# A change to a kernel

A Trainium2 kernel in raw Bass. Each change is traced through the code before it is run; then its result is given, and at the end why.

## The inputs

From the reference program:

~~~python
kernel_name = 'mk_metaformer_d1_conv_nhwc256_r4_6f48cd'
~~~

The reference program's inputs, by name, type and shape:

~~~text
x: float32 [2, 128, 16, 64]
L0_conv_t_norm: float32 [6, 64]
L0_conv_t_Win: float32 [6, 64, 296]
L0_conv_t_cw: float32 [6, 4, 160]
L0_conv_t_cb: float32 [6, 160]
L0_conv_t_dtb: float32 [6, 8]
L0_conv_t_Alog: float32 [6, 8]
L0_conv_t_D: float32 [6, 8]
L0_conv_t_gn: float32 [6, 128]
L0_conv_t_Wout: float32 [6, 128, 64]
L0_conv_b_norm: float32 [6, 64]
L0_conv_b_Win: float32 [6, 64, 296]
L0_conv_b_cw: float32 [6, 4, 160]
L0_conv_b_cb: float32 [6, 160]
L0_conv_b_dtb: float32 [6, 8]
L0_conv_b_Alog: float32 [6, 8]
L0_conv_b_D: float32 [6, 8]
L0_conv_b_gn: float32 [6, 128]
L0_conv_b_Wout: float32 [6, 128, 64]
L0_ffn_gate_w: float32 [64, 16]
L0_ffn_gate_b: float32 [16]
L0_ffn_w1: float32 [16, 64, 128]
L0_ffn_w2: float32 [16, 64, 128]
L0_ffn_w3: float32 [16, 128, 64]
~~~

## The kernel

This version passes the check below. Parts that the changes do not touch are left out, as marked.

~~~python
from contextlib import ExitStack
import concourse.bass as bass
from concourse import mybir
ALU = mybir.AluOpType
ACT = mybir.ActivationFunctionType
AX = mybir.AxisListType
F32 = mybir.dt.float32
BF16 = mybir.dt.bfloat16
P = 128
QUAD = 32
HALF = 64
NBATCH = 2
C = 64
T = 128
BANDS = 16
TOK = T * BANDS
# ... lines 17 to 19 left out
NPAIR = 8
DIN = 128
NST = 16
HEADS = 8
HD = DIN // HEADS
DCONV = 4
PADW = DCONV - 1
CONVD = DIN + 2 * NST
PROJ = 2 * DIN + 2 * NST + HEADS
E = 16
HID = 128
NPART = 3
FAR = -30000.0
CK = 512
NCK = TOK // CK
NJ = NBATCH * HALF // 8
R_TGT = NPART * HEADS
R_HIGH = QUAD
R_SEQ = R_HIGH + NPART * HEADS
R_TOK = HALF
LL, LH, HH = range(3)
# ... lines 41 to 43 left out
def pass_of(k):
    return k // NBATCH
def kind(k):
    return pass_of(k) % 2
class Turns:
# ... lines 49 to 58 left out
    def one(self, name, n, c=0):
        if n < NBLOCK:
            self.take(name, n, c)
    def two(self, name, n, c=0):
        if n < NBLOCK:
            self.take(name, n, c, 0)
            self.take(name, n, c, 1)
    def four(self, name, n):
        if n < NBLOCK:
            for j in range(4):
                self.take(name, n, j)
def ring_turns():
# ... lines 71 to 86 stand in the diff
    for k in range(NBLOCK):
        n = k + 1
        t.seg(k, 2)
        t.seg(k, 3)
        t.seg(k, 4)
        t.one("mean", n, 1)
        t.seg(k, 5)
        t.two("dt", n)
        t.seg(k, 6)
        t.one("dt_turned", n)
# ... lines 97 to 109 left out
def build(nc, a, out):
    with ExitStack() as ctx:
        def sb(name, shape, dt=F32):
            return ctx.enter_context(nc.sbuf_tensor(name, shape, dt))
        def sem(name):
            return ctx.enter_context(nc.semaphore(name))
# ... lines 116 to 122 left out
        ident = sb("ident", [P, P])
        identb = sb("identb", [P, P], BF16)
        tri = [sb("tri_time", [P, P]), sb("tri_bands", [P, P])]
# ... lines 126 to 128 left out
        eps6 = sb("eps6", [P, 1])
        eps5 = sb("eps5", [P, 1])
        rtmpl = sb("rtmpl", [P, 3, HEADS, HALF], BF16)
        rseq = sb("rseq", [P, HEADS, HALF], BF16)
        tok1h = sb("tok1h", [P, P], BF16)
        win = [sb(f"win{u}", [P, PROJ]) for u in range(2)]
        cw = [sb(f"cw{u}", [P, DCONV, CONVD]) for u in range(2)]
        wt = [sb(f"wt{u}", [P, DCONV, CONVD]) for u in range(2)]
        wdt = [sb(f"wdt{u}", [P, QUAD]) for u in range(2)]
# ... lines 138 to 140 left out
        N_COL, CBX_COL, CBC_COL, D_COL, GN_COL = range(5)
        head = [sb(f"head{u}", [P, 2, HEADS]) for u in range(2)]
        x_t = sb("x_t", [P, TOK])
        x_b = sb("x_b", [P, TOK])
        x_in = sb("x_in", [P, NJ, 2, C])
        h_t = sb("h_t", [P, 8, PADW + T])
        h_b = sb("h_b", [P, HALF, PADW + BANDS])
# ... lines 148 to 151 left out
        bc = [sb(f"bc{u}", [P, CK]) for u in range(2)]
# ... lines 153 to 160 left out
        parts = [sb(f"parts{s}", [P, NPAIR, HALF], BF16) for s in range(2)]
        lt = sb("lt", [P, 2, 2, NPAIR, HALF], BF16)
        rt = sb("rt", [P, 3, HEADS, NPAIR, HALF], BF16)
        em = sb("em", [P, EM_SLOTS, HEADS, 3 * HALF])
        gs = [sb(f"gs{u}", [P, NPAIR, 3 * HALF]) for u in range(2)]
        xdt = [sb(f"xdt{u}", [P, 2 * HEADS, 2, 2 * HD]) for u in range(2)]
        yt = [sb(f"yt{u}", [P, 4 * T]) for u in range(2)]
        yg = [sb(f"yg{u}", [P, 2, 2 * T]) for u in range(2)]
        ysq = [sb(f"ysq{u}", [P, 2, 2 * T]) for u in range(2)]
        rr = [sb(f"rr{u}", [P, 2 * T]) for u in range(2)]
# ... lines 171 to 177 stand in the diff
        s_wp = sem("weights_prepared")
        s_wstep = sem("weight_step")
        s_ea = sem("exp_a_log")
        s_ln1, s_tp, s_x0 = sem("norm_step"), sem("norm_transposed"), sem("x0_ready")
        s_full = [sem(f"ring{i}_filled") for i in range(RING)]
        s_read = [sem(f"ring{i}_read") for i in range(RING)]
        s_xsq, s_ms, s_lnx, s_rstd, s_h = (sem(n) for n in (
            "x_squared", "x_mean_square", "x_log", "rstd_ready", "h_ready"))
        s_pdt, s_pdone = sem("dt_projected"), sem("block_projected")
        s_dtf, s_dtv, s_dtn, s_dte, s_dtl, s_dt, s_dta = (sem(n) for n in (
            "dt_copied", "dt_biased", "dt_minus_abs", "dt_exp", "dt_log1p", "dt_ready", "dta_ready"))
        s_cum, s_hi, s_rest, s_mid, s_lo, s_lt = (sem(n) for n in (
            "cum_done", "cum_hi", "cum_rest", "cum_mid", "cum_lo", "cum_rows_ready"))
        s_xs, s_bc, s_zs = sem("xs_ready"), sem("bc_ready"), sem("zs_ready")
        s_cm = sem("c_rows_placed")
        s_cross = sem("residual_crossed")
        s_rt = sem("target_rows_placed")
        s_gram = sem("gram_copied")
        s_xt, s_xdt, s_w, s_y, s_yf, s_yg, s_ysq = (sem(n) for n in (
            "x_turned", "xdt_ready", "weighed", "y_ready", "y_bank_read", "y_gated", "y_squared"))
        s_o, s_lnr, s_r, s_on, s_x = (sem(n) for n in ("o_ready", "log_var", "r_ready", "o_normed", "x_updated"))
        sq = zs[0]
        x2 = xs[0]
# ... lines 201 to 223 left out
        LN_STEPS = 8
        s_out = sem("out_stored")
        s_ew = sem("expert_weights_loaded")
        s_bt2, s_x1, s_gate, s_mix, s_prob = (sem(n) for n in (
            "conv_transposed", "x1_ready", "gate_ready", "mix_step", "prob_exp"))
        s_sel, s_gt, s_gc = (sem(n) for n in ("selectors_made", "mix_transposed", "mix_rows_copied"))
        s_xm, s_h1, s_h2, s_gb, s_sil, s_hid, s_eo, s_oc2, s_ot, s_acc = (sem(n) for n in (
            "x_weighted", "h1_ready", "h2_ready", "mix_spread", "silu_done", "hidden_ready", "expert_out",
# ... lines 232 to 238 stand in the diff
            return t[:, TOK // 2 * (n % 2):TOK // 2 * (n % 2 + 1)]
        def x_chunk(n, c):
            if kind(n) == 0:
                return of_batch(x_t, n)[:, CK * c:CK * (c + 1)].rearrange("p (v t) -> p v t", v=4)
# ... lines 243 to 251 left out
        def conv_in(n, half, k, first, count):
            rows = slice(HALF * half, HALF * (half + 1))
# ... lines 254 to 276 left out
        def in_couple(k, ap):
            if kind(k) == 0:
                return ap.rearrange("p (u a t) -> p u a t", u=2, a=2)
            return ap.rearrange("p (t v) -> p t v", v=BANDS)
        def token_rows(dram, b, half, first, count):
            return dram[b].rearrange("t v c -> (t v) c").rearrange("(j p) c -> p j c", p=P)[
                :, 8 * half + first:8 * half + first + count, :]
        def rt_dmas(n):
            return 2 * len(BLOCKS[kind(n)])
        def rt_count(n):
            return 16 * sum(rt_dmas(m) for m in range(n + 1))
# ... lines 288 to 296 stand in the diff
                    kw = {"allow_slow_non_contiguous": True} if slow else {}
                    sp.dma_start(dst, src, **kw).then_inc(s_wld[u], 16)
                if g >= 2:
                    sp.wait_ge(s_wp, g - 1)
                    sp.wait_ge(s_yg, 4 * 2 * (g - 1))
                    sp.wait_ge(s_o, 4 * 2 * (g - 1))
                for d in range(2):
                    rows = slice(HALF * d, HALF * (d + 1))
                    load(win[u][rows, :], a[f"{nm}_Win"][l])
                    load(col[u][rows, N_COL:N_COL + 1], a[f"{nm}_norm"][l].rearrange("(c o) -> c o", o=1), True)
                load(cw[u][:], a[f"{nm}_cw"][l].partition_broadcast(P))
                load(col[u][:, CBX_COL:CBX_COL + 1], a[f"{nm}_cb"][l, 0:DIN].rearrange("(c o) -> c o", o=1), True)
                for j in range(4):
                    load(col[u][QUAD * j:QUAD * (j + 1), CBC_COL:CBC_COL + 1],
                         a[f"{nm}_cb"][l, DIN:CONVD].rearrange("(c o) -> c o", o=1), True)
                for h in range(HEADS):
# ... lines 313 to 317 left out
                load(head[u][:, 1, :], a[f"{nm}_Alog"][l].partition_broadcast(P))
            def cross(n):
# ... lines 320 to 326 stand in the diff
                            of_batch(x_b, n)[HALF * th:HALF * (th + 1)].rearrange(
                                "p (a v t) -> p a v t", a=2, v=8)[:, vh],
                            of_batch(x_t, n)[HALF * vh:HALF * (vh + 1)].rearrange(
                                "p (v h t) -> p v h t", v=8, h=2)[:, :, th, :]).then_inc(s_cross, 16)
            def c_rows(n):
                sp.wait_ge(s_bc, 2 * (n + 1))
                if n >= 2:
                    sp.wait_ge(s_gram, 4 * (n - 1))
                sp.dma_start(cm[n % 2][0:P - NST, :], bc[n % 2][NST:P, :]).then_inc(s_cm, 16)
            def target_rows(n):
                sp.wait_ge(s_lt, 2 * n + 2)
                if n >= 1:
                    q, count = turn["seg", n - 1, NPAIR - 1, HH]
                    sp.wait_ge(s_full[q], count + 1)
                for blk in BLOCKS[kind(n)]:
                    rows = slice(0, R_TGT) if blk == LL else slice(R_HIGH, R_HIGH + R_TGT)
                    for ab in range(2):
                        sp.dma_start(
# ... lines 345 to 355 stand in the diff
                if k % 2 == 0 and k >= 2 and pass_of(k) + 1 < NPASS:
                    weights_in(pass_of(k) + 1)
                if n < NBLOCK:
                    if kind(n) == 0:
                        cross(n)
                    c_rows(n)
                    target_rows(n)
            sp.wait_ge(s_x, 4 * NBLOCK)
            sp.wait_ge(s_yg, 4 * NBLOCK)
            sp.wait_ge(s_xt, 4 * NBLOCK)
            for b in range(2):
                rows = slice(C * b, C * b + C)
                sp.dma_start(w1s[rows], a["w1"].rearrange("e c h -> c e h")).then_inc(s_ew, 16)
                sp.dma_start(w2s[rows], a["w2"].rearrange("e c h -> c e h")).then_inc(s_ew, 16)
                sp.dma_start(gate_w[rows, b, :], a["gate_w"]).then_inc(s_ew, 16)
            sp.dma_start(w3s[:], a["w3"].rearrange("e h c -> h e c")).then_inc(s_ew, 16)
            sp.dma_start(gate_b[:], a["gate_b"].partition_broadcast(P)).then_inc(s_ew, 16)
            for q in range(NCK):
                sp.wait_ge(s_acc, q + 1)
# ... lines 375 to 377 left out
            sp.wait_ge(s_out, 16 * 2 * NCK)
        @block.gpsimd
        def _(pool):
            made = [0]
            def const(ins):
                made[0] += 1
                ins.then_inc(s_const, 1)
                pool.wait_ge(s_const, made[0])
            def select(ap, pattern, base, mult, op, fill):
                const(pool.affine_select(out=ap, in_=ap, compare_op=op, fill=fill, base=base, pattern=pattern,
                                         channel_multiplier=mult))
            const(pool.memset(eps6[:], 1e-6))
            const(pool.memset(eps5[:], 1e-5))
            const(pool.memset(mean64[:], 0.0))
            for b in range(2):
                const(pool.memset(mean64[C * b:C * b + C, C * b:C * b + C], 1.0 / C))
            const(pool.memset(ident[:], 0.0))
            select(ident[:], [[-1, P]], 0, 1, ALU.not_equal, 1.0)
# ... lines 396 to 415 stand in the diff
                def step(ins):
                    steps[0] += 1
                    ins.then_inc(s_wstep, 1)
                    pool.wait_ge(s_wstep, steps[0])
                pool.wait_ge(s_wld[u], 16 * N_WLD * (g // 2 + 1))
                if g >= 2:
# ... lines 422 to 453 stand in the diff
            seqv = rseq[R_HIGH:R_TOK].rearrange("p h (q v) -> p h q v", q=4)
            const(pool.memset(rseq[R_HIGH:R_TOK], FAR))
            select(seqv, [[0, HEADS], [-1, 4], [0, BANDS]], -q0, 1, ALU.not_equal, 0.0)
            select(seqv, [[0, HEADS], [0, 4], [0, BANDS]], -q0, 1, ALU.is_ge, 0.0)
            select(seqv, [[0, HEADS], [0, 4], [0, BANDS]], q0 + 3, -1, ALU.is_ge, 0.0)
            for blk in (LL, HH):
                const(pool.tensor_tensor(out=rtmpl[R_HIGH:R_TOK, blk], in0=rtmpl[R_HIGH:R_TOK, blk],
                                         in1=rseq[R_HIGH:R_TOK], op=ALU.add))
# ... lines 462 to 471 stand in the diff
                pool.wait_ge(s_yg, m + 1)
                if m >= 2:
                    pool.wait_ge(s_o, m - 1)
                pool.tensor_tensor(out=ysq[c % 2][:], in0=yg[c % 2][:], in1=yg[c % 2][:], op=ALU.mult
                                   ).then_inc(s_ysq, 1)
            def add_x(k, c):
# ... lines 478 to 480 left out
                pool.tensor_tensor(out=couple_to(k, c), in0=in_couple(k, on[c % 2][:]), in1=couple_from(k, c),
                                   op=ALU.add).then_inc(s_x, 1)
# ... lines 483 to 503 left out
            for r in range(NPART):
                v = target[0][QUAD * r:QUAD * (r + 1)].rearrange("p e (b c) -> p e b c", b=2)
                selector(pool.affine_select(out=v, in_=v, compare_op=ALU.not_equal, fill=1.0, base=0,
                                            pattern=[[-1, E], [-E, 2], [0, C]], channel_multiplier=1))
# ... lines 508 to 521 stand in the diff
                    pe.wait_ge(s_read[q], count)
                return ring[q][:]
            def filled(ins, *key):
                ins.then_inc(s_full[turn[key][0]], 1)
            def mean(n, c):
                pe.wait_ge(s_xsq, 2 * n + c + 1)
                o = take("mean", n, c)
                filled(pe.matmul(o, mean64[:], xsq[:, c, :], start=True, stop=True), "mean", n, c)
            def project_dt(n):
                u = pass_of(n) % 2
                pe.wait_ge(s_h, 2 * n + 2)
                pe.wait_ge(s_wp, pass_of(n) + 1)
                o = [take("dt", n, 0, half) for half in range(2)]
                for j in range(4):
                    for half in range(2):
                        rows = slice(HALF * half, HALF * (half + 1))
# ... lines 538 to 559 left out
            def turn_parts(n):
                pe.wait_ge(s_lo, n + 1)
                o = take("parts", n, 0).bitcast(BF16)
                for i in range(NPAIR):
                    tr = pe.transpose(o[0:HALF, P * i:P * (i + 1)], parts[kind(n)][:, i, :], identb[:])
                filled(tr, "parts", n, 0)
            def project_x(n, c):
                u = pass_of(n) % 2
                o = [take("x", n, c, half) for half in range(2)]
                for k in range(DCONV):
                    for half in range(2):
                        rows = slice(HALF * half, HALF * (half + 1))
# ... lines 572 to 575 left out
            def project_z(n, c):
                u = pass_of(n) % 2
                o = [take("z", n, c, half) for half in range(2)]
                for half in range(2):
                    rows = slice(HALF * half, HALF * (half + 1))
# ... lines 581 to 586 left out
            def project_bc(n):
                u = pass_of(n) % 2
                o = [take("bc", n, 0, half) for half in range(2)]
                for k in range(DCONV):
                    for j in range(4):
                        for half in range(2):
                            rows = slice(HALF * half, HALF * (half + 1))
                            mm = pe.matmul(o[half][QUAD * j:QUAD * (j + 1), 0:2 * T], wt[u][rows, k, DIN:CONVD],
                                           conv_in(n, half, k, 2 * j, 2), start=(k == 0), stop=(k == DCONV - 1))
                            if k == DCONV - 1 and j == 3:
                                filled(mm, "bc", n, 0, half)
            def gram(n):
# ... lines 599 to 601 left out
                for u in range(2):
                    at = (wide + HALF) * u
                    for half in range(2):
                        lo, hi = (0, wide) if half == 0 else (wide, wide + HALF)
                        for ab in range(2):
                            for j in range(4):
                                rows = slice(QUAD * j, QUAD * j + NST)
# ... lines 609 to 632 left out
            def mix_states(k, i):
# ... lines 634 to 640 left out
                at = T * (i % 2)
                for first in (0, 1):
                    lo, hi = (0, wide) if first == 0 else (wide, wide + HALF)
                    to = at + (HALF if first else 0)
                    for r in range(2):
                        for q in range(HEADS // 2):
                            for ab in range(2):
                                rows = slice(HALF * ab, HALF * (ab + 1))
# ... lines 649 to 663 left out
                                   out_half(k, ysq[c % 2][:], half), start=True, stop=True)
                mm.then_inc(s_o, 1)
# ... lines 666 to 683 stand in the diff
            decays(0, 1)
            for k in range(NBLOCK):
# ... lines 686 to 727 left out
                if n + 1 < NBLOCK:
                    mean(n + 1, 0)
                if more:
                    turn_x(n, 0)
                    decays(n, 0)
                    decays(n, 1)
# ... lines 734 to 743 stand in the diff
                    pe.wait_ge(s_x0, NCK + j // 4 + 1)
                mm = pe.matmul(bank[4][:, 2 * E * j:2 * E * (j + 1)], x2[:, P * j:P * j + P],
# ... lines 746 to 748 left out
            for i in range(2):
                ptb = bank[6 + i][:].bitcast(BF16)
                for k in range(NJ // 2):
                    t = pe.transpose(ptb[0:NPART * QUAD, P * k:P * (k + 1)], mparts[:, NJ // 2 * i + k, :], identb[:])
                t.then_inc(s_gt, 1)
            pe.wait_ge(s_gc, 2)
            pe.wait_ge(s_sel, 1 + NPART)
# ... lines 756 to 761 left out
            def experts_in(k):
                e, cols = k % E, slice(CK * (k // E), CK * (k // E) + CK)
                for b in range(2):
                    rows = slice(C * b, C * b + C)
                    if k:
                        pe.wait_ge(s_sil, 2 * k - 1 + b)
                    pe.matmul(bank[2 * b][:], w1s[rows, e, :], x2[rows, cols], start=True, stop=True).then_inc(s_h1, 1)
                pe.wait_ge(s_xm, k + 1)
                for b in range(2):
                    rows = slice(C * b, C * b + C)
# ... lines 772 to 793 left out
            for k in range(NCK * E):
# ... lines 795 to 797 left out
                if k + 2 < NCK * E:
# ... lines 799 to 801 left out
            expert_out(NCK * E - 1)
            sum_to_tokens(NCK - 1)
# ... lines 804 to 815 stand in the diff
            def filled(*key):
                q, count = turn[key]
# ... lines 818 to 820 left out
                ins.then_inc(s_read[turn[key][0]], 1)
            def square_x(n, c):
# ... lines 823 to 829 stand in the diff
                act.activation(in_chunk(n, xsq[:, c, :]), x_chunk(n, c), ACT.Square).then_inc(s_xsq, 1)
            def rstd_of(n, c):
                o = filled("mean", n, c)
                if n >= 1:
                    act.wait_ge(s_h, 2 * (n - 1) + c + 1)
                act.activation(rstd[:, c, :], o, ACT.Ln, bias=eps6[:]).then_inc(s_read[turn["mean", n, c][0]], 1)
                act.wait_ge(s_read[turn["mean", n, c][0]], turn["mean", n, c][1] + 1)
                act.activation(rstd[:, c, :], rstd[:, c, :], ACT.Exp, scale=-0.5).then_inc(s_rstd, 1)
            def copy_dt(n):
                for half in range(2):
                    o = filled("dt", n, 0, half)
                    if n >= 1 and half == 0:
                        q, count = turn["dt_turned", n - 1, 0]
                        act.wait_ge(s_full[q], count + 1)
                    act.activation(by_half(dtf[:], half, 0, 2), in_half(o[:, 0:2 * T]), ACT.Copy
                                   ).then_inc(s_read[turn["dt", n, 0, half][0]], 1)
                q, count = turn["dt", n, 0, 1]
                act.wait_ge(s_read[q], count + 1)
                act.nop().then_inc(s_dtf, 2)
            def softplus(n):
                act.wait_ge(s_dtn, n + 1)
                act.activation(dte[:], dtn[:], ACT.Exp).then_inc(s_dte, 1)
                act.wait_ge(s_dte, n + 1)
                act.activation(dte[:], dte[:], ACT.Ln, bias=1.0).then_inc(s_dtl, 1)
            def exp_a(g):
                u = g % 2
                act.wait_ge(s_wld[u], 16 * N_WLD * (g // 2 + 1))
                act.activation(head[u][:, 1, :], head[u][:, 1, :], ACT.Exp).then_inc(s_ea, 1)
# ... lines 858 to 865 left out
            def inverse_root(k, c):
# ... lines 867 to 870 left out
                act.activation(rr[c % 2][:], oss[:, 2 * T:4 * T], ACT.Ln, bias=eps6[:], scale=1.0 / DIN).then_inc(s_lnr, 1)
                act.wait_ge(s_lnr, m + 1)
                act.activation(rr[c % 2][:], rr[c % 2][:], ACT.Exp, scale=-0.5).then_inc(s_r, 1)
            def silu_x(n, c):
# ... lines 875 to 878 left out
                for half in range(2):
                    o = filled("x", n, c, half)
                    emptied(act.activation(by_half(xs[n % 2][:], half, 4 * c, 4), in_half(o), ACT.Silu,
                                           bias=col[u][:, CBX_COL:CBX_COL + 1]), "x", n, c, half)
# ... lines 883 to 894 left out
            def silu_bc(n):
                u = pass_of(n) % 2
                if n >= 2:
                    act.wait_ge(s_cm, 16 * (n - 1))
                for half in range(2):
                    o = filled("bc", n, 0, half)
                    emptied(act.activation(by_half(bc[n % 2][:], half, 0, 2), in_half(o[:, 0:2 * T]), ACT.Silu,
                                           bias=col[u][:, CBC_COL:CBC_COL + 1]), "bc", n, 0, half)
                q, count = turn["bc", n, 0, 1]
                act.wait_ge(s_read[q], count + 1)
                act.nop().then_inc(s_bc, 2)
            def copy_gram(n):
                w = HALF * len(BLOCKS[kind(n)])
                for j in range(4):
                    o = filled("gram", n, j)
                    if n >= 2:
                        act.wait_ge(s_w, NPAIR * (n - 2) + 2 * j + 2)
# ... lines 912 to 915 left out
                    act.nop().then_inc(s_gram, 1)
            square_x(0, 0)
# ... lines 918 to 936 stand in the diff
            for k in range(NBLOCK):
                n = k + 1
# ... lines 939 to 943 left out
                if more:
                    square_x(n, 1)
# ... lines 946 to 968 left out
                if k % 2 == 0 and k >= 2 and pass_of(k) + 1 < NPASS:
                    exp_a(pass_of(k) + 1)
# ... lines 971 to 973 left out
                if n + 1 < NBLOCK:
                    rstd_of(n + 1, 0)
                if more:
# ... lines 977 to 983 stand in the diff
            act.wait_ge(s_x0, 2 * NCK)
            act.wait_ge(s_gt, 1)
            act.activation(cum_t[0:NPART * QUAD, 0:NJ // 2, :].rearrange("p j t -> p (j t)"),
                           bank[6][:].bitcast(BF16)[0:NPART * QUAD, :], ACT.Copy).then_inc(s_gc, 1)
            def copy_sum(q):
# ... lines 989 to 991 left out
                act.activation(moe, bank[6][:], ACT.Copy).then_inc(s_oc2, 1)
            for k in range(NCK * E):
                for b in range(2):
# ... lines 995 to 997 left out
                    act.activation(sil[k % 2][b], bank[2 * b][:], ACT.Silu).then_inc(s_sil, 1)
                if k % E == 0 and k:
                    copy_sum(k // E - 1)
            copy_sum(NCK - 1)
        @block.vector
        def _(dve):
# ... lines 1004 to 1028 stand in the diff
                return ring[q][:]
            def h_of(n, c):
                dve.wait_ge(s_rstd, 2 * n + c + 1)
                if n >= 1:
                    dve.wait_ge(s_pdone, n)
                dve.tensor_tensor(h_chunk(n, c), x_chunk(n, c), in_chunk(n, rstd[:, c, :]), ALU.mult).then_inc(s_h, 1)
# ... lines 1035 to 1044 stand in the diff
                                      [P, 4, 4, HEADS]), ALU.add).then_inc(s_read[turn["dt_turned", n, 0][0]], 1)
                q, count = turn["dt_turned", n, 0]
                dve.wait_ge(s_read[q], count + 1)
                dve.scalar_tensor_tensor(out=dtn[:], in0=dtv[:], scalar=-1.0, in1=dtv[:], op0=ALU.mult,
                                         op1=ALU.min).then_inc(s_dtn, 1)
# ... lines 1050 to 1055 stand in the diff
                if n >= 1:
                    q, count = turn["cum", n - 1, 0]
                    dve.wait_ge(s_full[q], count + 1)
                dve.tensor_tensor(dta[:].rearrange("p (i h) -> p i h", h=HEADS),
                                  dt[n % 2][:].rearrange("p (i h) -> p i h", h=HEADS),
                                  head[u][:, 1, :].rearrange("p (o h) -> p o h", o=1).to_broadcast([P, 16, HEADS]),
                                  ALU.mult).then_inc(s_dta, 1)
            def split_cum(n):
                o = filled("cum", n, 0)[:, 0:P].rearrange("p (i a h) -> p i a h", a=2, h=HEADS)
                if n >= 1:
                    q, count = turn["parts", n - 1, 0]
                    dve.wait_ge(s_full[q], count + 1)
                pv = parts[kind(n)][:].rearrange("p i (a q) -> p i a q", a=2)
                def part(r):
                    return pv[:, :, :, HEADS * r:HEADS * (r + 1)]
                r4 = rest[:].rearrange("p (i a h) -> p i a h", a=2, h=HEADS)
                dve.tensor_copy(part(0), o).then_inc(s_hi, 1)
                dve.wait_ge(s_hi, n + 1)
                dve.tensor_tensor(r4, o, part(0), ALU.subtract).then_inc(s_read[turn["cum", n, 0][0]], 1)
                q, count = turn["cum", n, 0]
                dve.wait_ge(s_read[q], count + 1)
                dve.tensor_copy(part(1), r4).then_inc(s_mid, 1)
                dve.wait_ge(s_mid, n + 1)
                dve.tensor_tensor(part(2), r4, part(1), ALU.subtract).then_inc(s_lo, 1)
            def rows_of_cum(n):
                o = filled("parts", n, 0).bitcast(BF16)
                if n >= 2:
                    q, count = turn["seg", n - 2, NPAIR - 1, HH]
                    dve.wait_ge(s_full[q], count + 1)
                    dve.wait_ge(s_rt, rt_count(n - 2))
                for u in range(2):
                    dve.tensor_copy(lt[0:HALF, n % 2, :, 4 * u:4 * u + 4, :].rearrange("p a i t -> p i a t"),
                                    o[0:HALF, CK * u:CK * (u + 1)].rearrange("p (i a t) -> p i a t", i=4, a=2)
                                    ).then_inc(s_lt, 1)
                dve.wait_ge(s_lt, 2 * n + 2)
                dve.nop().then_inc(s_read[turn["parts", n, 0][0]], 1)
            def x_dt(n, c):
# ... lines 1093 to 1097 left out
                dve.tensor_tensor(v, xtb[:].rearrange("p (k r d) -> p k r d", r=2, d=HD),
                                  dt[n % 2][:, 32 * c:32 * (c + 1)].rearrange("p (k r o) -> p k r o", r=2, o=1)
                                  .to_broadcast([P, 2 * HEADS, 2, HD]), ALU.mult).then_inc(s_xdt, 1)
            def weigh(n, i):
# ... lines 1102 to 1107 left out
                dve.tensor_tensor(e, e, gs[n % 2][:, i:i + 1, 0:wide].to_broadcast([P, HEADS, wide]),
                                  ALU.mult).then_inc(s_w, 1)
            def add_skip(k, c):
                m = 4 * k + c
                dve.wait_ge(s_y, 2 * m + 2)
                for ab in range(2):
                    ins = dve.scalar_tensor_tensor(
# ... lines 1115 to 1118 left out
            def gate_y(k, c):
# ... lines 1120 to 1125 left out
                dve.tensor_tensor(yg[c % 2][:].rearrange("p u t -> p (u t)"), yt[c % 2][:],
                                  zs[k % 2][:, 4 * T * c:4 * T * (c + 1)], ALU.mult).then_inc(s_yg, 1)
            def norm_out(k, c):
                m = 4 * k + c
                dve.wait_ge(s_r, m + 1)
                if m >= 2:
                    dve.wait_ge(s_x, m - 1)
# ... lines 1133 to 1157 stand in the diff
                x_dt(k, 1)
                if k:
                    norm_out(k - 1, 3)
# ... lines 1161 to 1185 left out
                if more:
                    rows_of_cum(n)
# ... lines 1188 to 1193 left out
            for c in range(NCK):
                dve.wait_ge(s_bt2, c + 1)
# ... lines 1196 to 1203 stand in the diff
                ins.then_inc(s_mix, 1)
                dve.wait_ge(s_mix, made2[0])
            def over_e(t):
                return t[:].rearrange("p (t o) -> p t o", o=1).to_broadcast([P, NT2, E])
            dve.wait_ge(s_gate, 1)
            mixed(dve.tensor_tensor(prob, bank[4][:].rearrange("p (t e) -> p t e", e=E),
                                    gate_b[:].rearrange("p (o e) -> p o e", o=1).to_broadcast([P, NT2, E]), ALU.add))
            mixed(dve.tensor_reduce(top[0][:], prob, AX.X, ALU.max))
            mixed(dve.tensor_tensor(prob, prob, over_e(top[0]), ALU.subtract))
# ... lines 1213 to 1242 left out
            dve.tensor_copy(cum_t[0:NPART * QUAD, NJ // 2:, :].rearrange("p j t -> p (j t)"),
                            bank[7][:].bitcast(BF16)[0:NPART * QUAD, :]).then_inc(s_gc, 1)
            def add_sum(q):
                dve.wait_ge(s_ot, q + 1)
                v = x_in[:, 4 * q:4 * q + 4, :, :].rearrange("p j b c -> p (j b c)")
                dve.tensor_tensor(v, bank[7][:], v, ALU.add).then_inc(s_acc, 1)
            def weigh_x(k):
# ... lines 1250 to 1252 left out
                dve.tensor_tensor(xm[k % 2], x2[:, CK * (k // E):CK * (k // E) + CK], bank[4 + k % 2][:],
                                  ALU.mult).then_inc(s_xm, 1)
            weigh_x(0)
            for k in range(NCK * E):
                if k + 1 < NCK * E:
                    weigh_x(k + 1)
                for b in range(2):
# ... lines 1260 to 1263 left out
                    dve.tensor_tensor(hidden[k % 2][b], sil[k % 2][b], bank[2 * b + 1][:], ALU.mult).then_inc(s_hid, 1)
# ... lines 1265 to 1286 left out
~~~

## The check

Each version is built for the chip and then run in the instruction-level simulator with its race detector on. The run must end, and the outputs must be finite and agree with the reference within bounds. A version can fail by a data race, a semaphore race, a deadlock, NaN or inf, wrong values, a read of memory that it has not written, or a refusal by the build. The simulator fills memory that was never written with NaN and refuses most reads of bytes that still belong to an earlier tile.

## Change 1, to the kernel above

~~~diff
--- before.py
+++ after.py
@@ -71,16 +71,16 @@
     t = Turns()
     t.one("mean", 0, 0)
     t.one("mean", 0, 1)
-    t.one("mean", 1, 0)
     t.two("dt", 0)
     t.one("dt_turned", 0)
+    t.two("bc", 0)
     t.one("cum", 0)
     t.two("x", 0, 0)
-    t.two("bc", 0)
+    t.one("parts", 0)
     t.two("x", 0, 1)
-    t.one("parts", 0)
     t.two("z", 0, 0)
     t.two("z", 0, 1)
+    t.one("mean", 1, 0)
     t.four("gram", 0)
     t.seg(0, 0)
     t.seg(0, 1)
@@ -171,7 +171,7 @@
         on = [sb(f"on{u}", [P, 2 * T]) for u in range(2)]
         stat = sb("stat", [P, NJ * 2])
         stat2 = sb("stat2", [P, NJ * 2])
-        s_ld = sem("x_loaded")
+        s_ld = [sem(f"x{b}_loaded") for b in range(NBATCH)]
         s_const = sem("constants_made")
         s_rep = sem("constants_copied")
         s_wld = [sem(f"weights{u}_loaded") for u in range(2)]
@@ -232,7 +232,7 @@
             "sum_copied", "sum_transposed", "accumulated"))
         bank = ring + [xtb, ybank[:, 0, :], ybank[:, 1, :], oss]
         N_FIRST = 7
-        n_const = [0] * 4
+        n_const = [0] * 5
         N_WLD = 22
         names = ("t", "b")
         def of_batch(t, n):
@@ -288,9 +288,9 @@
         block = ctx.enter_context(nc.Block())
         @block.sync
         def _(sp):
-            for b in range(NBATCH):
+            def x_load(b):
                 for half in range(2):
-                    sp.dma_start(x_in[:, 8 * b:8 * (b + 1), half, :], token_rows(a["x"], b, half, 0, 8)).then_inc(s_ld, 16)
+                    sp.dma_start(x_in[:, 8 * b:8 * (b + 1), half, :], token_rows(a["x"], b, half, 0, 8)).then_inc(s_ld[b], 16)
             def weights_in(g):
                 l, nm, u = g // 2, names[g % 2], g % 2
                 def load(dst, src, slow=False):
@@ -320,7 +320,7 @@
                 if n >= 2:
                     sp.wait_ge(s_x, 4 * (n - 1))
                 else:
-                    sp.wait_ge(s_x0, NCK)
+                    sp.wait_ge(s_x0, 2 * (n + 1))
                 for vh in range(2):
                     for th in range(2):
                         sp.dma_start(
@@ -345,11 +345,13 @@
                             rt[R_TGT + NPART * ab:R_TGT + NPART * (ab + 1), blk, :, :, :].rearrange(
                                 "r h i t -> r h (i t)"),
                             lt[rows, n % 2, ab, :, :].rearrange("k i t -> k (i t)")).then_inc(s_rt, 16)
+            x_load(0)
             weights_in(0)
+            x_load(1)
             weights_in(1)
             cross(0)
+            c_rows(0)
             sp.wait_ge(s_rep, 12)
-            c_rows(0)
             target_rows(0)
             for k in range(NBLOCK):
                 n = k + 1
@@ -396,20 +398,30 @@
             assert made[0] == N_FIRST
             const(pool.tensor_copy(identb[:], ident[:]))
             const(pool.memset(h_t[:], 0.0))
-            const(pool.memset(h_b[:], 0.0))
             for u in range(2):
                 const(pool.memset(wdt[u][:], 0.0))
-            for s in range(2):
-                const(pool.memset(tri[s][:], -1.0))
-                select(tri[s][:], [[1, P]], 0, -1, ALU.is_ge, 0.0)
+            const(pool.memset(tri[0][:], -1.0))
+            select(tri[0][:], [[1, P]], 0, -1, ALU.is_ge, 0.0)
             const(pool.memset(tri[0][0:HALF, HALF:P], 0.0))
-            select(tri[1][:].rearrange("p (a v) -> p a v", v=BANDS), [[-BANDS, P // BANDS], [0, BANDS]], 0, 1,
-                   ALU.is_ge, 0.0)
             const(pool.memset(lows[:], 0.0))
             for b in range(2):
                 const(pool.memset(lows[HALF * b:HALF * (b + 1), HALF * b:HALF * (b + 1)], -1.0))
             const(pool.memset(ones64[:], 1.0))
             n_const[0] = made[0]
+            def parts_ones(s):
+                const(pool.memset(parts[s][:], 0.0))
+                for ab in range(2):
+                    rows = slice(HALF * ab, HALF * (ab + 1))
+                    const(pool.memset(parts[s][rows, :, R_TGT + NPART * ab:R_TGT + NPART * (ab + 1)], 1.0))
+            parts_ones(0)
+            const(pool.memset(tok1h[:], 0.0))
+            select(tok1h[R_TOK:P].rearrange("p (a t) -> p a t", a=2), [[0, 2], [-1, HALF]], 0, 1, ALU.not_equal, 1.0)
+            n_const[1] = made[0]
+            const(pool.memset(rtmpl[:], 0.0))
+            for r in range(NPART):
+                select(rtmpl[0:R_TGT, LL], [[-1, HEADS], [0, HALF]], -HEADS * r, 1, ALU.not_equal, -1.0)
+                select(rtmpl[0:R_TGT, LH], [[-1, HEADS], [0, HALF]], -HEADS * r, 1, ALU.not_equal, -1.0)
+                select(rtmpl[R_HIGH:R_HIGH + R_TGT, HH], [[-1, HEADS], [0, HALF]], -HEADS * r, 1, ALU.not_equal, -1.0)
             steps = [0]
             def weights_made(g):
                 u = g % 2
@@ -422,32 +434,14 @@
                     pool.wait_ge(s_pdone, 2 * (g - 1))
                 step(pool.tensor_tensor(out=win[u][:], in0=win[u][:], in1=col[u][:, N_COL:N_COL + 1].to_broadcast(
                     [P, PROJ]), op=ALU.mult))
+                step(pool.tensor_copy(wdt[u][:, 0:HEADS], win[u][:, DIN + CONVD:PROJ]))
                 step(pool.tensor_tensor(
                     out=wt[u][:], in0=cw[u][:],
                     in1=win[u][:, DIN:DIN + CONVD].rearrange("p (o n) -> p o n", o=1).to_broadcast([P, DCONV, CONVD]),
                     op=ALU.mult))
-                step(pool.tensor_copy(wdt[u][:, 0:HEADS], win[u][:, DIN + CONVD:PROJ]))
                 pool.tensor_tensor(out=wo[u][:], in0=wo_raw[u][:], in1=col[u][:, GN_COL:GN_COL + 1].to_broadcast(
                     [P, C]), op=ALU.mult).then_inc(s_wp, 1)
-            for s in range(2):
-                const(pool.memset(parts[s][:], 0.0))
-                for ab in range(2):
-                    rows = slice(HALF * ab, HALF * (ab + 1))
-                    const(pool.memset(parts[s][rows, :, R_TGT + NPART * ab:R_TGT + NPART * (ab + 1)], 1.0))
-            for ab in range(2):
-                v = parts[1][HALF * ab:HALF * (ab + 1), :, R_SEQ:R_SEQ + 4]
-                const(pool.memset(v, 1.0))
-                select(v, [[0, NPAIR], [-BANDS, 4]], 0, 1, ALU.is_ge, 0.0)
-                select(v, [[0, NPAIR], [BANDS, 4]], BANDS - 1, -1, ALU.is_ge, 0.0)
-            n_const[1] = made[0]
             weights_made(0)
-            const(pool.memset(tok1h[:], 0.0))
-            select(tok1h[R_TOK:P].rearrange("p (a t) -> p a t", a=2), [[0, 2], [-1, HALF]], 0, 1, ALU.not_equal, 1.0)
-            const(pool.memset(rtmpl[:], 0.0))
-            for r in range(NPART):
-                select(rtmpl[0:R_TGT, LL], [[-1, HEADS], [0, HALF]], -HEADS * r, 1, ALU.not_equal, -1.0)
-                select(rtmpl[0:R_TGT, LH], [[-1, HEADS], [0, HALF]], -HEADS * r, 1, ALU.not_equal, -1.0)
-                select(rtmpl[R_HIGH:R_HIGH + R_TGT, HH], [[-1, HEADS], [0, HALF]], -HEADS * r, 1, ALU.not_equal, -1.0)
             for blk in (LL, HH):
                 select(rtmpl[R_TOK:P, blk], [[0, HEADS], [1, HALF]], 0, -1, ALU.is_ge, FAR)
             q0 = R_SEQ - R_HIGH
@@ -462,10 +456,22 @@
             n_const[2] = made[0]
             for u in range(2):
                 const(pool.memset(xdt[u][:], 0.0))
+            n_const[3] = made[0]
+            const(pool.memset(h_b[:], 0.0))
+            const(pool.memset(tri[1][:], -1.0))
+            select(tri[1][:], [[1, P]], 0, -1, ALU.is_ge, 0.0)
+            select(tri[1][:].rearrange("p (a v) -> p a v", v=BANDS), [[-BANDS, P // BANDS], [0, BANDS]], 0, 1,
+                   ALU.is_ge, 0.0)
+            parts_ones(1)
+            for ab in range(2):
+                v = parts[1][HALF * ab:HALF * (ab + 1), :, R_SEQ:R_SEQ + 4]
+                const(pool.memset(v, 1.0))
+                select(v, [[0, NPAIR], [-BANDS, 4]], 0, 1, ALU.is_ge, 0.0)
+                select(v, [[0, NPAIR], [BANDS, 4]], BANDS - 1, -1, ALU.is_ge, 0.0)
             const(pool.memset(gate_w[:], 0.0))
             const(pool.iota(rank[:], pattern=[[-1, E]], base=E, channel_multiplier=0,
                             allow_small_or_imprecise_dtypes=True))
-            n_const[3] = made[0]
+            n_const[4] = made[0]
             weights_made(1)
             def square_y(k, c):
                 m = 4 * k + c
@@ -508,14 +514,13 @@
         @block.tensor
         def _(pe):
             pe.wait_ge(s_const, N_FIRST)
-            def to_features(done, tiles):
-                for j in range(NJ):
-                    t = pe.transpose(bank[j // 4][:, P * (j % 4):P * (j % 4) + P], tiles(j), ident[:])
+            def to_features(done, tiles, b, into):
+                for j in range(NJ // 2):
+                    t = pe.transpose(bank[into + j // 4][:, P * (j % 4):P * (j % 4) + P], tiles(NJ // 2 * b + j), ident[:])
                     if j % 4 == 3:
                         t.then_inc(done, 1)
             pe.wait_ge(s_ln1, LN_STEPS)
-            to_features(s_tp, lambda j: sq[:, P * j:P * j + P])
-            pe.wait_ge(s_x0, NCK)
+            to_features(s_tp, lambda j: sq[:, P * j:P * j + P], 0, 4)
             def take(*key):
                 q, count = turn[key]
                 if count:
@@ -666,18 +671,20 @@
             pe.wait_ge(s_const, n_const[0])
             mean(0, 0)
             mean(0, 1)
-            mean(1, 0)
             project_dt(0)
             turn_dt(0)
+            project_bc(0)
             sum_dt(0)
             project_x(0, 0)
-            project_bc(0)
+            pe.wait_ge(s_ln1, 2 * LN_STEPS)
+            to_features(s_tp, lambda j: sq[:, P * j:P * j + P], 1, 6)
+            turn_parts(0)
             project_x(0, 1)
-            pe.wait_ge(s_const, n_const[1])
-            turn_parts(0)
             project_z(0, 0)
             project_z(0, 1)
+            mean(1, 0)
             gram(0)
+            pe.wait_ge(s_x0, NCK)
             turn_x(0, 0)
             pe.wait_ge(s_rep, 12)
             decays(0, 0)
@@ -734,10 +741,12 @@
             project_out(NBLOCK - 1, 3)
             pe.wait_ge(s_x, 4 * NBLOCK)
             pe.wait_ge(s_on, 4 * NBLOCK)
-            to_features(s_bt2, lambda j: x_t[:, P * j:P * j + P])
+            for b in range(2):
+                to_features(s_bt2, lambda j: x_t[:, P * j:P * j + P], b, 2 * b)
             pe.wait_ge(s_x1, NCK)
-            pe.wait_ge(s_ln1, 2 * LN_STEPS)
-            to_features(s_tp, lambda j: sq[:, P * j:P * j + P])
+            for b in range(2):
+                pe.wait_ge(s_ln1, (3 + b) * LN_STEPS)
+                to_features(s_tp, lambda j: sq[:, P * j:P * j + P], b, 2 * b)
             pe.wait_ge(s_ew, 16 * 8)
             for j in range(NJ):
                 if j % 4 == 0:
@@ -804,12 +813,14 @@
         @block.scalar
         def _(act):
             def norm_scalar(k, eps):
+                tok = slice(TOK // 2 * (k % 2), TOK // 2 * (k % 2 + 1))
+                at = slice(NJ * (k % 2), NJ * (k % 2 + 1))
                 act.wait_ge(s_ln1, LN_STEPS * k + 3)
-                act.activation(x2[:], sq[:], ACT.Square).then_inc(s_ln1, 1)
+                act.activation(x2[:, tok], sq[:, tok], ACT.Square).then_inc(s_ln1, 1)
                 act.wait_ge(s_ln1, LN_STEPS * k + 5)
-                act.activation(stat2[:], stat2[:], ACT.Ln, bias=eps[:], scale=1.0 / C).then_inc(s_ln1, 1)
+                act.activation(stat2[:, at], stat2[:, at], ACT.Ln, bias=eps[:], scale=1.0 / C).then_inc(s_ln1, 1)
                 act.wait_ge(s_ln1, LN_STEPS * k + 6)
-                act.activation(stat2[:], stat2[:], ACT.Exp, scale=-0.5).then_inc(s_ln1, 1)
+                act.activation(stat2[:, at], stat2[:, at], ACT.Exp, scale=-0.5).then_inc(s_ln1, 1)
             act.preload_act_table_set("natural_log_exp_and_others")
             act.wait_ge(s_const, N_FIRST)
             norm_scalar(0, eps6)
@@ -823,7 +834,7 @@
                 if n >= 2:
                     act.wait_ge(s_x, 4 * (n - 2) + 2 * c + 2)
                 else:
-                    act.wait_ge(s_x0, NCK)
+                    act.wait_ge(s_x0, 2 * (n + 1))
                 if n >= 1:
                     q, count = turn["mean", n - 1, c]
                     act.wait_ge(s_full[q], count + 1)
@@ -918,19 +929,20 @@
             square_x(0, 1)
             rstd_of(0, 0)
             rstd_of(0, 1)
-            square_x(1, 0)
+            norm_scalar(1, eps6)
+            copy_dt(0)
             exp_a(0)
-            exp_a(1)
-            rstd_of(1, 0)
-            copy_dt(0)
             softplus(0)
             act.preload_act_table_set("silu_and_others")
+            silu_bc(0)
             silu_x(0, 0)
-            silu_bc(0)
+            square_x(1, 0)
             silu_x(0, 1)
             silu_z(0, 0)
             silu_z(0, 1)
             act.preload_act_table_set("natural_log_exp_and_others")
+            rstd_of(1, 0)
+            exp_a(1)
             copy_gram(0)
             exps(0, 0)
             exps(0, 1)
@@ -977,7 +989,8 @@
                     exps(n, 0)
                     exps(n, 1)
             inverse_root(NBLOCK - 1, 3)
-            norm_scalar(1, eps5)
+            norm_scalar(2, eps5)
+            norm_scalar(3, eps5)
             act.wait_ge(s_mix, 3)
             act.activation(prob, prob, ACT.Exp).then_inc(s_prob, 1)
             act.preload_act_table_set("silu_and_others")
@@ -1004,25 +1017,36 @@
             tm = sq[:].rearrange("p (t c) -> p t c", c=C)
             xi = x_in[:].rearrange("p j b c -> p (j b) c")
             sq2 = x2[:].rearrange("p (t c) -> p t c", c=C)
+            def norm_parts(k):
+                b = k % 2
+                return (v[:, NJ * b:NJ * (b + 1)] for v in (xi, tm, sq2, stat[:], stat2[:]))
             def spread(ap, n):
-                return ap.rearrange("p (t o) -> p t o", o=1).to_broadcast([P, NJ * 2, n])
-            def norm_vector(k):
-                dve.tensor_reduce(stat[:], xi, AX.X, ALU.add).then_inc(s_ln1, 1)
+                return ap.rearrange("p (t o) -> p t o", o=1).to_broadcast([P, NJ, n])
+            def center(k):
+                x, d, d2, st, st2 = norm_parts(k)
+                dve.tensor_reduce(st, x, AX.X, ALU.add).then_inc(s_ln1, 1)
                 dve.wait_ge(s_ln1, LN_STEPS * k + 1)
-                dve.tensor_scalar(stat[:], stat[:], 1.0 / C, None, ALU.mult).then_inc(s_ln1, 1)
+                dve.tensor_scalar(st, st, 1.0 / C, None, ALU.mult).then_inc(s_ln1, 1)
                 dve.wait_ge(s_ln1, LN_STEPS * k + 2)
-                dve.tensor_tensor(tm, xi, spread(stat[:], C), ALU.subtract).then_inc(s_ln1, 1)
+                dve.tensor_tensor(d, x, spread(st, C), ALU.subtract).then_inc(s_ln1, 1)
+            def sum_squares(k):
+                x, d, d2, st, st2 = norm_parts(k)
                 dve.wait_ge(s_ln1, LN_STEPS * k + 4)
-                dve.tensor_reduce(stat2[:], sq2, AX.X, ALU.add).then_inc(s_ln1, 1)
+                dve.tensor_reduce(st2, d2, AX.X, ALU.add).then_inc(s_ln1, 1)
+            def divide(k):
+                x, d, d2, st, st2 = norm_parts(k)
                 dve.wait_ge(s_ln1, LN_STEPS * k + 7)
-                dve.tensor_tensor(tm, tm, spread(stat2[:], C), ALU.mult).then_inc(s_ln1, 1)
-            def from_banks(k, dst):
-                for c in range(NCK):
-                    dve.wait_ge(s_tp, NCK * k + c + 1)
-                    dve.tensor_copy(dst[:, CK * c:CK * (c + 1)], bank[c][:]).then_inc(s_x0, 1)
-            dve.wait_ge(s_ld, 16 * 4)
-            norm_vector(0)
-            from_banks(0, x_t)
+                dve.tensor_tensor(d, d, spread(st2, C), ALU.mult).then_inc(s_ln1, 1)
+            def from_banks(k, into, dst):
+                for c in range(2):
+                    at = CK * (2 * (k % 2) + c)
+                    dve.wait_ge(s_tp, 2 * k + c + 1)
+                    dve.tensor_copy(dst[:, at:at + CK], bank[into + c][:]).then_inc(s_x0, 1)
+            dve.wait_ge(s_ld[0], 16 * 2)
+            center(0)
+            sum_squares(0)
+            divide(0)
+            from_banks(0, 4, x_t)
             def filled(*key):
                 q, count = turn[key]
                 dve.wait_ge(s_full[q], count + 1)
@@ -1035,10 +1059,6 @@
             def bias_dt(n):
                 u = pass_of(n) % 2
                 o = filled("dt_turned", n, 0)
-                if n == 0 or n == 1:
-                    dve.wait_ge(s_ea, 2)
-                else:
-                    dve.wait_ge(s_ea, pass_of(n) + 1)
                 dve.tensor_tensor(dtv[:].rearrange("p (j u h) -> p j u h", j=4, u=4),
                                   o.rearrange("p (u j r) -> p j u r", u=4, j=4)[:, :, :, 0:HEADS],
                                   head[u][:, 0, :].rearrange("p (o q h) -> p o q h", o=1, q=1).to_broadcast(
@@ -1050,6 +1070,7 @@
             def finish_dt(n):
                 u = pass_of(n) % 2
                 dve.wait_ge(s_dtl, n + 1)
+                dve.wait_ge(s_ea, pass_of(n) + 1)
                 dve.scalar_tensor_tensor(out=dt[n % 2][:], in0=dtv[:], scalar=0.0, in1=dte[:], op0=ALU.max,
                                          op1=ALU.add).then_inc(s_dt, 1)
                 dve.wait_ge(s_dt, n + 1)
@@ -1133,25 +1154,32 @@
                 dve.tensor_tensor(on[c % 2][:], oss[:, 0:2 * T], rr[c % 2][:], ALU.mult).then_inc(s_on, 1)
             h_of(0, 0)
             h_of(0, 1)
-            bias_dt(0)
-            finish_dt(0)
+            dve.wait_ge(s_ld[1], 16 * 2)
+            center(1)
             dve.wait_ge(s_const, n_const[1])
-            split_cum(0)
-            dve.wait_ge(s_const, n_const[2])
             for u in range(2):
                 dve.memset(lt[0:HALF, u], 0.0).then_inc(s_rep, 1)
                 dve.tensor_copy(lt[R_TOK:P, u].rearrange("p a i t -> p (a i) t"), tok1h[R_TOK:P, 0:HALF].rearrange(
                     "p (o t) -> p o t", o=1).to_broadcast([HALF, 2 * NPAIR, HALF])).then_inc(s_rep, 1)
-            dve.wait_ge(s_rep, 4)
-            rows_of_cum(0)
+            sum_squares(1)
+            bias_dt(0)
+            divide(1)
+            finish_dt(0)
+            split_cum(0)
+            dve.wait_ge(s_const, n_const[2])
             for i in range(NPAIR):
                 dve.tensor_copy(rt[:, :, :, i, :].rearrange("p b h t -> p (b h) t"),
                                 rtmpl[:].rearrange("p b h t -> p (b h) t")).then_inc(s_rep, 1)
+            dve.wait_ge(s_rep, 4)
+            rows_of_cum(0)
+            from_banks(1, 6, x_t)
             dve.wait_ge(s_const, n_const[3])
             x_dt(0, 0)
             for k in range(NBLOCK):
                 n = k + 1
                 more = n < NBLOCK
+                if k == 1:
+                    dve.wait_ge(s_const, n_const[4])
                 if more:
                     h_of(n, 0)
                 weigh(k, 0)
@@ -1196,8 +1224,12 @@
                 v = x_in[:].rearrange("p j b c -> p (j b c)")[:, CK * c:CK * (c + 1)]
                 dve.tensor_tensor(v, bank[c][:], v, ALU.add).then_inc(s_x1, 1)
             dve.wait_ge(s_x1, NCK)
-            norm_vector(1)
-            from_banks(1, x2)
+            for k in (2, 3):
+                center(k)
+                sum_squares(k)
+                divide(k)
+            for k in (2, 3):
+                from_banks(k, 2 * (k % 2), x2)
             made2 = [0]
             def mixed(ins):
                 made2[0] += 1
~~~

### Trace

1. Hunks in order.
- Ring turns: `bc` moves before `cum`, `parts` before `x,0,1`, `mean,1,0` after `z`.
- `s_ld` becomes one semaphore per batch.
- `n_const` gets 5 entries.
- `x_load(b)` is split out.
- `cross` waits for `s_x0 >= 2*(n+1)`.
- SP order: `x_load(0)`, `weights_in(0)`, `x_load(1)`, `weights_in(1)`, `cross(0)`, `c_rows(0)`, then the `s_rep` wait.
- Pool: `tok1h` and the first `rtmpl` steps move before `weights_made(0)`; the `wdt` copy moves up; `h_b`, `tri[1]`, `parts[1]`, `gate_w`, `rank` move under `n_const[4]`.
- PE: `to_features` works per batch into banks 4-5 (batch 0) and 6-7 (batch 1); the `s_x0 >= NCK` wait moves before `turn_x(0, 0)`; the `n_const[1]` wait goes; the tail runs per batch.
- ACT: `norm_scalar` per batch; `square_x` waits `2*(n+1)`; prologue reordered; tail k = 2, 3.
- DVE: the norm is split in three; the `s_ea` wait moves to `finish_dt`; prologue reordered; `n_const[4]` wait at k == 1; tail k = 2, 3.

2. Ring order. PE issues mean00, mean01, dt, dt_turned, bc, cum, x0, parts, x1, z0, z1, mean10, gram. This matches the new turn list. `bank = ring + [xtb, ybank[:, 0, :], ybank[:, 1, :], oss]` with indices up to 7 gives RING = 4. Banks 4-7 are xtb, the two y banks and oss, so the transposes stay out of the ring.

3. `s_ln1` counts. Each k adds 3 (center), 1 (Square), 1 (sum_squares), 2 (Ln, Exp) and 1 (divide), which is 8. In `center(1)` the first reduce has no wait of its own, but `from_banks(0)` waited on `s_tp`, and PE raised that only after `s_ln1 >= 8`. So count 9 belongs to that reduce. In the tail, `center(2)` follows `s_x1`, long after 16. `center(3)` directly follows `divide(2)`: divide gives 24, the reduce gives 25, both on DVE, and `wait_ge(s_ln1, 25)` needs both. PE's wait for 24 is met by the divide if DVE retires in order, since the PSUM page of the Trainium skill calls the VectorE queue strict FIFO. The two touch different halves of `sq` and `stat`.

4. Deadlock in the prologue. ACT `norm_scalar(1)` needs 11 from `center(1)`, which follows `h_of(0, *)`, fed by the earlier `rstd_of(0, *)`. Ln needs 13 from `sum_squares(1)`, which sits behind `n_const[1]` (Pool, no outside wait) and before `bias_dt(0)`. ACT reaches 15, runs `copy_dt(0)`, PE runs `turn_dt(0)`, DVE runs `bias_dt(0)` and `divide(1)` (16). PE waits for 16 after `project_x(0, 0)`, then transposes and runs `turn_parts(0)`, which needs `s_lo` from `split_cum(0)`. DVE `rows_of_cum(0)` then `from_banks(1)` gives `s_x0 = 4`. ACT `square_x(1, 0)` waits for 4; everything it needs comes from PE work issued before x(0,1). Ring slots in round-robin: bc takes slots 1, 2, cum 3, x0 takes 0, 1, parts 2. Their earlier readers are `rstd_of`, `copy_dt`, `bias_dt` and `silu_bc`, all issued earlier. No cycle forms, provided the omitted `take` rotates this way.

5. `x2 = xs[0]` against `silu_x(0, 0)`. Batch 1's squares go to `x2[:, 1024:2048]`, written by ACT and read by `sum_squares(1)`. ACT waited for 13 before Ln, so that read is complete before the later `silu_x(0, *)` on ACT writes `xs[0]`. Closed by `act.wait_ge(s_ln1, LN_STEPS * k + 5)`.

6. `sq = zs[0]` against `silu_z(0, *)`. PE reads `sq[:, 1024:2048]` in the batch-1 transposes. `silu_z(0, 0)` comes after `square_x(1, 0)` on ACT, which waits `s_x0 >= 4`. That count follows `from_banks(1)`, which waited `s_tp >= 3, 4`. The transposes have therefore finished reading.

7. Banks. Batch 0 uses banks 4-5, read by `from_banks(0, 4)`; `turn_x(0, 0)` is the first later writer of xtb, behind `pe.wait_ge(s_x0, NCK)`. Batch 1 uses banks 6-7; `mix_states` and `project_out` come after the same wait. In the tail, b = 0 gives banks 0-1 and b = 1 gives banks 2-3, as before. `s_tp` runs 5..8 and `from_banks` waits 2k+c+1 = 5, 6, 7, 8. It writes `x2` columns 0..2047 after `divide(3)`, when every read of the squares is done. `s_x0` reaches 5..8, agreeing with `NCK + j // 4 + 1`.

8. Moved `s_ea` wait. `bias_dt(0)` reads `head[0][:, 0, :]`, loaded by DMA. It waits on dt_turned, which follows PE's `s_wp >= 1`, which follows Pool's `s_wld` wait. The chain orders the load. `exp_a` writes only `head[u][:, 1, :]`. `finish_dt` waits `pass_of(n) + 1`: n = 0, 1 need 1, n = 2 needs 2 from `exp_a(1)` in the prologue. Increments come from ACT in order.

9. Removed `pe.wait_ge(s_const, n_const[1])`. `turn_parts(0)` reads `parts[0]` after `s_lo`, and DVE waited `n_const[1]` before `split_cum(0)`. The ones are ordered through DVE. `tok1h` is inside `n_const[1]` for the `lt` copies; `rtmpl` is finished at `n_const[2]`, the wait before the `rt` copies. `s_rep` still totals 4 + 8 = 12. The wait for 4 now comes after the eight `rt` copies are issued, but those sit later on the same DVE queue than the four `lt` instructions, so 4 still names those.

10. Late constants. `kind(n)` is 1 first at n = 2, prepared in trip k = 1. DVE waits `n_const[4]` there before `h_of(2, 0)` writes `h_b` and `split_cum(2)` writes `parts[1]`. PE reads `tri[1]` in `sum_dt(2)` and the `h_b` padding in `project_x`, after `project_dt(2)` waited `s_h >= 6` and `s_wp >= 2`; `weights_made(1)` follows `n_const[4]` on Pool. In trip k = 0, `h_of(1, 0)` is kind 0 and writes `h_t`. `xdt` is covered by `n_const[3]`. The line that makes `rank` and `gate_w` visible in the tail follows the same DVE wait.

11. `cross`. `cross(0)` reads batch 0 of `x_t` after `s_x0 >= 2`, columns 0..1023, which `from_banks(0)` wrote; `cross(1)` needs 4. `square_x(0, c)` reads columns within 0..1023. Each `s_ld[b]` has two DMAs and a wait for the full 32. `x_in[:, 8b:8b+8]` maps to `xi[:, 16b:16b+16]`, the slice `norm_parts` takes. `s_cross` waits are left out. `cross(1)` still follows `target_rows(0)`, which follows `s_lt`.

12. `c_rows(0)` before the `s_rep` wait touches only `bc[0]` and `cm[0]`, behind `s_bc >= 2`. `xsq[:, 0]` for `square_x(1, 0)` waits on mean(0,0) filled; `rstd_of(1, 0)` waits `s_h >= 1`. Square under the silu set: the Trainium skill's ScalarE page states that the compiler places a load before any activation that needs one, so values are not at stake. `bc[0]` is written before `silu_x`, with no shared bytes.

13. Weighing. No cycle, no unwritten read and no count mismatch was found in the printed lines. The riskiest new accesses are the batch-1 transposes reading `sq`, aliased with `zs[0]`, closed by `act.wait_ge(s_x0, 2 * (n + 1))` in `square_x(1, 0)`, and banks 6-7, closed by `pe.wait_ge(s_x0, NCK)`. A semaphore complaint on `s_rep >= 4` or `s_ln1 >= 24` remains the residual possibility. The version is expected to pass.

Verdict before the run: it passes the check (chance of passing: 66 in 100).

### Result

The version failed with a data race.

~~~text
RaceCondition: Serialization hazard (Pool instruction with Q7 core 4 reading SBUF partitions 64-79 then Pool instruction with Q7 core 0 reading SBUF partitions 64-79): the earlier instruction is Pool instruction #42 and engine Pool is only synchronized with Pool instructions through #41 when the current instruction issues; two Q7 cores both reading, or both writing, the same 16 SBUF partitions at the same time can corrupt data and hang the Pool engine (seen on trn2 hardware). Make the Pool engine wait for the earlier instruction's completion before it issues the current one.
Earlier instruction:
I-769 :  PL TensorTensor wait:S[weight_step]>=3 out=[dt.float32@wo0_set:[[64, 128], [1, 64]]] in=[dt.float32@wo_raw0_set:[[64, 128], [1, 64]], dt.float32@col0_set+4:[[5, 128], [0, 64]]] op=AluOpType.mult  update:S[weights_prepared]++1
Current instruction:
I-770 :  PL TensorScalarAffineSelect out=[dt.bfloat16@rtmpl_set+98304:[[1536, 64], [1, 512]]] in=[R[Pool_val_-957718528_771], dt.bfloat16@rtmpl_set+98304:[[1536, 64], [1, 512]]] base=0 pattern=[[0, 8], [1, 64]] channel_multiplier=-1 compare_op=AluOpType.is_ge fill_value=nan  update:S[constants_made]++1
~~~

## Trying a fix

The earlier instruction, Pool #42, is the last `tensor_tensor` of `weights_made(0)`. It starts at partition 0, so Q7 core 4 reads partitions 64-79 of `wo_raw0` and `col0`. It raises only `s_wp`, and Pool's own waits reach #41 (`weight_step` 3). The current instruction is `select(rtmpl[R_TOK:P, blk], ...)`; it starts at partition 64, so core 0 reads 64-79. Before the change, `const(pool.memset(tok1h[:], 0.0))` and its wait stood between them. Moving the `tok1h` and `rtmpl` lines ahead of `weights_made(0)` removed that separation. Pool has to wait for the `wo` product's completion. The wait belongs in `weights_made`, after the `s_wp` increment: calls run with g = 0, 1, ... and each adds one, so the count is `g + 1`, and every later call is covered too.

~~~diff
--- before.py
+++ after.py
@@ -442,4 +442,5 @@
                 pool.tensor_tensor(out=wo[u][:], in0=wo_raw[u][:], in1=col[u][:, GN_COL:GN_COL + 1].to_broadcast(
                     [P, C]), op=ALU.mult).then_inc(s_wp, 1)
+                pool.wait_ge(s_wp, g + 1)
             weights_made(0)
             for blk in (LL, HH):
~~~

With the wait, #42 is complete before the affine select issues, so cores 4 and 0 cannot both read partitions 64-79. Only Pool raises `s_wp` in the printed lines, once per call, so `g + 1` is reachable and adds no cycle. The remaining risk is a second fault that the early stop hid, in the reordered prologue or in the overlapping `s_rep` and `s_ln1` counts; the printed order of both looks sound. Chance of passing: 82 in 100.

The patched version passed the check.

The run confirms that the wait closes the reported fault and that the moved prologue passes as a whole; the patched version was not run on a chip. The patch cures the fault and keeps the change. It gives up the overlap of each `wo` product with the next Pool instruction, in later calls too, where no run showed a need. A wait just before the first `for blk in (LL, HH):` would cover this call alone. That the later calls come once each and in the order of `g`, on which the count `g + 1` rests, stands on left-out lines.

## Why change 1 failed

The deciding rule is the message's: two Q7 cores must not both read, or both write, the same 16 partitions at once. The Trainium skill's "GPSIMD Engine Reference" states that a core starts the next Pool instruction once its own share is done. Before the change, the `tok1h` memset, over all 128 partitions and without an SBUF input, likely kept each core on its own partitions, and its `const` wait came before the first `select`. Whether the cores meet on trn2 depends on timing.

The trace in hindsight. No step traced the Pool queue's new neighbours. Step 1 noted "`tok1h` and the first `rtmpl` steps move before `weights_made(0)`", and step 9 checked only the readers: "`rtmpl` is finished at `n_const[2]`, the wait before the `rt` copies". No step asked whether every Pool instruction is followed by its own wait.

Step 12's conclusion about the table load is not contradicted: the patched version keeps the same order of activations. The lines behind the residual semaphore worries of step 13 stand unchanged in the patched version, so they were not the fault. Step 13 was wrong to name the batch-1 transposes and banks 6-7 as the riskiest new accesses, since the fault lay on the Pool queue.

To carry over. When raw Bass Pool code is reordered, find each Pool instruction with no Pool wait directly after it that covers its completion and look at every Pool instruction that now follows it up to a Pool wait that covers its completion or an explicit Pool drain. If one of these starts at another partition, so that different cores both read, or both write, the same 16 partitions, a Pool wait that implies the first one's completion, or an explicit Pool drain, must lie between them.
